# A change to a kernel

A Trainium2 kernel in raw Bass for eight cores. Each change is traced through the code before it is run; then its result is given, and at the end why.

## The inputs

From the reference program:

~~~python
kernel_name = 'mk_sandwich_d1_jaxref_1024_ee0b01'
def setup_inputs(seed: int = 0):
    np.random.seed(seed)
    _w = jnp.asarray
    def _L0_attn_setup():
        import jax, jax.numpy as jnp
        import numpy as np
        DIM = 1024
        def _circ_conv(x, key):
            D = x.shape[-1]
            return jnp.fft.irfft(jnp.fft.rfft(x, axis=-1) * jnp.fft.rfft(key), n=D, axis=-1)
        def _circ_corr(x, key):
            D = x.shape[-1]
            return jnp.fft.irfft(jnp.fft.rfft(x, axis=-1) * jnp.conj(jnp.fft.rfft(key)), n=D, axis=-1)
        key = jax.random.key(seed)
        k0, k1, k2 = jax.random.split(key, 3)
        B, T, D = (4, 2048, DIM)
        x = jax.random.normal(k0, (B, T, D), dtype=jnp.float32)
        bind_key = jax.random.normal(k1, (D,), dtype=jnp.float32) * 0.02
        unbind_key = jax.random.normal(k2, (D,), dtype=jnp.float32) * 0.02
        gate = jnp.ones((1,), dtype=jnp.float32)
        decay = jnp.asarray(0.9, dtype=jnp.float32)
        return {'x': x, 'bind_key': bind_key, 'unbind_key': unbind_key, 'gate': gate, 'decay': decay}
    _L0_attn_in = _L0_attn_setup()
    def _L0_ffn_setup():
        import jax, jax.numpy as jnp
        import numpy as np
        DIM = 1024
        HIDDEN = 3072
        SCALE = 1.0 / 127.0
        def _dequant(w_int, dtype):
            return w_int.astype(dtype) * jnp.asarray(SCALE, dtype)
        key = jax.random.key(seed)
        k_x, k_g, k_u, k_d = jax.random.split(key, 4)
        x = jax.random.normal(k_x, (4, 2048, DIM), dtype=jnp.float32)
        w_gate = jax.random.randint(k_g, (HIDDEN, DIM), -127, 128, dtype=jnp.int32)
        w_up = jax.random.randint(k_u, (HIDDEN, DIM), -127, 128, dtype=jnp.int32)
        w_down = jax.random.randint(k_d, (DIM, HIDDEN), -127, 128, dtype=jnp.int32)
        return {'x': x, 'w_gate': w_gate, 'w_up': w_up, 'w_down': w_down}
    _L0_ffn_in = _L0_ffn_setup()
    _d = {
        "L0_attn_x": _L0_attn_in["x"],
        "L0_attn_bind_key": _L0_attn_in["bind_key"],
        "L0_attn_unbind_key": _L0_attn_in["unbind_key"],
        "L0_attn_gate": _L0_attn_in["gate"],
        "L0_attn_decay": _L0_attn_in["decay"],
        "L0_ffn_w_gate": _L0_ffn_in["w_gate"],
        "L0_ffn_w_up": _L0_ffn_in["w_up"],
        "L0_ffn_w_down": _L0_ffn_in["w_down"],
    }
    _x0 = _d["L0_attn_x"]
    _d["L0_attn_x"] = jax.random.normal(jax.random.fold_in(jax.random.key(seed), 1), (8, 2048, 1024), dtype=_x0.dtype)
    del _x0
    return _d
~~~

## The kernel

This version passes the check below. Parts that the changes do not touch are left out, as marked.

~~~python
import itertools
import numpy as np
from contextlib import ExitStack
import concourse.bass as bass
import concourse.mybir as mybir
from concourse.bass_utils import run_bass_kernel_spmd
F32 = mybir.dt.float32
F16 = mybir.dt.float16
BF16 = mybir.dt.bfloat16
I32 = mybir.dt.int32
AF = mybir.ActivationFunctionType
ALU = mybir.AluOpType
TN = 16
ND = 8
NH = 24
NSLOT = 4
EPS = 1e-5
INV_D = 1.0 / 1024.0
INV127 = 1.0 / 127.0
UPS = INV127 * INV127
SLOTS = [(e, c) for c in range(2) for e in range(NSLOT)] + [(e, c) for e in range(NSLOT, 16) for c in range(2)]
UP_END = {e: max(n for n, (f, c) in enumerate(SLOTS) if f == e) for e in range(16)}
SCAN = {16 + 24 * (ch - 2) + d: (ch, d) for ch in (2, 3) for d in range(ND)}
RETR = {25 + 24 * (t // 4 - 2) + 4 * (t % 4) - (t == 15): t for t in range(8, 16)}
X1 = {s + 2: t for s, t in RETR.items()}
LN2 = {s + 3: t for s, t in RETR.items()}
STAT = {16 + 2 * i: 12 + i for i in range(4)}
XHAT = {24 + 4 * i: 12 + i for i in range(4)}
FOLD = {26 + 4 * i: 12 + i for i in range(4)}
TSUM = {41 + 2 * i: i for i in range(4)}
X2 = {s + 4: t for s, t in RETR.items() if t < 14}
TURN = {s + 7 + (t == 12): t for s, t in RETR.items() if t < 14}
X2T2 = {s + 8: t for s, t in RETR.items() if t < 13}
ORD_OUT = [tuple(t for j in range(4) for t in (8 * hf + 4 + j, 8 * hf + j)) for hf in range(2)]
class Sig:
    def __init__(self, sem, step, at, counting):
        self.sem, self.step, self.at, self.n, self.counting = sem, step, at, 0, counting
    def up(self, *item):
        self.n += self.step
        self.at[item] = self.n
        return self.sem, self.step
    def __getitem__(self, item):
        item = item if isinstance(item, tuple) else (item,)
        return self.sem, self.at.get(item, self.step) if self.counting else self.at[item]
def build_nc():
    at = {}
    program(at, True)
    return program(at, False)
def wslot(e):
    return e % 4 if e < 12 else e % 3
def wprev(e):
    return max((f for f in range(e) if wslot(f) == wslot(e)), default=None)
def program(at, counting):
    nc = bass.Bass("TRN2", target_bir_lowering=False)
    xin = nc.dram_tensor("xin", [TN, 128, 1024], F32, kind="ExternalInput")
    hki = nc.dram_tensor("hki", [128, 789], F32, kind="ExternalInput")
    csti = nc.dram_tensor("csti", [128, 256], F16, kind="ExternalInput")
    csei = nc.dram_tensor("csei", [128, 384], F16, kind="ExternalInput")
    cspi = nc.dram_tensor("cspi", [128, 512], F16, kind="ExternalInput")
    idni = nc.dram_tensor("idni", [128, 128], F16, kind="ExternalInput")
    scai = nc.dram_tensor("scai", [128, 2], F32, kind="ExternalInput")
    wgu = nc.dram_tensor("wgu", [NH, 128, 2048], I32, kind="ExternalInput")
    wdt = nc.dram_tensor("wdt", [128, NH * 1024], I32, kind="ExternalInput")
    xsp = nc.dram_tensor("xsp", [TN, 128, 1024], F32)
    out = nc.dram_tensor("out", [TN, 128, 1024], F32, kind="ExternalOutput")
    es = ExitStack()
    def sig(name, step=1):
        return Sig(es.enter_context(nc.semaphore("s_" + name)), step, at.setdefault(name, {}), counting)
    def dsig(name):
        return sig(name, 16)
    top = [16512]
    def sbuf(name, cols, dt, nbytes, off=None):
        if off is None:
            off = top[0]
            top[0] += (nbytes + 31) // 32 * 32
        return nc.alloc_sbuf_tensor_at(name, [128, cols], dt, offset=off), off
    X, XOFF = [], []
# ... lines 78 to 83 left out
    HOFF = [h0 + 2048 * e for e in range(NH)]
    WD, WDOFF = sbuf("wd", NH * 1024, F16, NH * 2048)
    WGU, WOFF = [], []
# ... lines 87 to 90 left out
    V, VOFF = [], []
# ... lines 92 to 96 left out
    SIL = [sbuf(f"sil{i}", 512, F16, 1024)[0] for i in range(2)]
    G, GOFF = sbuf("g", 1408, BF16, 2816)
    PW, _ = sbuf("pw", 512, F32, 2048)
    L, _ = sbuf("l", 512, F16, 1024)
    IDN, _ = sbuf("idn", 128, F16, 256)
    STA, _ = sbuf("sta", 12 * 8, F32, 48 * 8)
    MV, _ = sbuf("mv", 2 * TN, F32, 8 * TN)
# ... lines 104 to 106 left out
    Z, NHF, ONCE, HG = col("z", 1), col("nhf", 1), col("once", 1), col("hg", 1)
# ... lines 108 to 110 left out
    MA, TA, MB, TB, GF = col("ma"), col("ta"), col("mb"), col("tb"), col("gf")
    assert top[0] <= 229368, top[0]
    LF, _ = sbuf("lf", 512, F32, 2048, HOFF[0])
    CST, _ = sbuf("cst", 256, F16, 512, HOFF[1])
    CSE, _ = sbuf("cse", 384, F16, 768, HOFF[1] + 512)
    HKF, _ = sbuf("hkf", 789, F32, 3156, HOFF[2])
    WARM, _ = sbuf("warm", 512, BF16, 1024, HOFF[5])
    HK, _ = sbuf("hk", 789, BF16, 1578, HOFF[8])
    CSP, _ = sbuf("csp", 512, F16, 1024, HOFF[9])
    WGU.append(sbuf("wgu3", 2048, F16, 4096, HOFF[12])[0])
    XH = [[sbuf(f"xh{c}_{i}", 1024, F16, 2048, HOFF[b + i])[0] for i in range(4)] for c, b in enumerate((20, 12, 20, 20))]
    ZT = [sbuf(f"zt{c}", 4096, BF16, 8192, HOFF[b])[0] for c, b in enumerate((16, 8, 16, 16))]
    XT = [sbuf(f"xt{i}", 1024, F16, 2048, HOFF[14 + i])[0] for i in range(2)]
    G32, _ = sbuf("g32", 1024, F32, 4096, WDOFF + 5 * 8192)
    GP, _ = sbuf("gp", 896, BF16, 1792, WDOFF + 5 * 8192 + 4096)
    GM, _ = sbuf("gm", 896, BF16, 1792, WDOFF + 5 * 8192 + 4096 + 1792)
    G2, _ = sbuf("g2", 1024, F32, 4096, WDOFF + 4 * 8192)
    JNK = [sbuf(f"jnk{i}", 1024, BF16, 2048, HOFF[6 + i])[0] for i in range(2)]
# ... lines 129 to 132 left out
    WP = [[sbuf(f"wp{i}{j}", 2048, F16, 4096, o)[0] for j, o in enumerate(oo)]
          for i, oo in enumerate(((XOFF[0], XOFF[1]), (XOFF[2], XOFF[3]), (XOFF[7], HOFF[22])))]
    WPH, _ = sbuf("wph", 8192, F16, 16384, HOFF[16])
    WS = [[sbuf(f"ws{i}{j}", 1536, F16, 3072, XOFF[4] + 6144 * i + 3072 * j)[0] for j in range(2)] for i in range(2)]
    HALL1, _ = sbuf("hall1", 22 * 1024, F16, 22 * 2048, HOFF[0])
    HTOP, _ = sbuf("htop", 2 * 1024, F16, 2 * 2048, XOFF[2])
    WA = [[sbuf(f"wa{k}{j}", 2048, F16, 4096, o)[0] for j, o in enumerate(oo)]
          for k, oo in ((8, (WDOFF + 4 * 8192, WDOFF + 4 * 8192 + 4096)), (9, (HOFF[20], WOFF[1])),
                        (10, (XOFF[7], HOFF[22])), (11, (WOFF[2], WOFF[0])))]
    TA_ = [sbuf(f"ta{i}", 2048, F16, 4096, XOFF[i])[0] for i in range(4)]
    TS = (dict(zip((5, 6, 7, 4), ((TA_[0], 512, 0), (TA_[1], 512, 0), (TA_[2], 512, 0), (TA_[3], 512, 0)))),
# ... lines 144 to 146 left out
    SILP = SIL + [sbuf(f"silp{i}", 512, F16, 1024, VOFF[1] + 2048 + 1024 * i)[0] for i in range(2)]
# ... lines 148 to 151 left out
    SH = [[sbuf(f"sh{i}{j}", 1536, F16, 3072, o)[0] for j, o in enumerate(oo)]
          for i, oo in enumerate(((XOFF[7], XOFF[6] + 1024, WOFF[2]), (XOFF[0], XOFF[0] + 3072, XOFF[3]),
                                  (XOFF[4], XOFF[4] + 3072, XOFF[4] + 6144)))]
    XR = [None] * TN
    for t, o in zip(ORD_OUT[0][0:4] + ORD_OUT[1], XOFF[0:4] + XOFF[8:12] + WOFF + [XOFF[7]]):
        XR[t] = sbuf(f"xr{t}", 1024, F32, 4096, o)[0]
    HR = [sbuf(f"hr{i}", 4096, F32, 16384, HOFF[8 * i])[0] for i in range(3)]
    HRP = {6: (0, 0), 2: (1, 256), 7: (1, 0), 3: (2, 256)}
    ps = lambda n, cols, dt: es.enter_context(nc.psum_tensor(n, [128, cols], dt))
    PA, PB, PC = ps("pa", 1024, F32), ps("pb", 1024, F32), ps("pc", 1024, F32)
    PS = ps("psc", 512, F32)
    PT = ps("pt", 1024, F16)
    SR = [PA[:, 0:512], PA[:, 512:1024], PS[:], PC[:, 0:512], PC[:, 512:1024]]
    RP = [PB, PC]
# ... lines 166 to 175 left out
    gate_done, up_done, block_done, down_done, prod_done = (sig(n) for n in ("gate", "up", "block", "down", "prod"))
    v_const, bn_done, stat_done, zt_v, s8_done, v_half = (sig(n) for n in ("vconst", "bn", "stat", "ztv", "s8", "vhalf"))
    v_done, x1_done, x2t_v, folded, fold_strip = (sig(n) for n in ("v", "x1", "x2tv", "fold", "gfold"))
    h_done, token_sum, part_done, fin_done = (sig(n) for n in ("h", "tsum", "part", "fin"))
# ... lines 180 to 184 left out
    def zt0(d):
        return zt_v[0, d] if d in (0, 3, 4) else zt_a[0, d]
    def wcol(hf, k, j, col, n):
        if (hf, k) == (1, 2):
            o = 1024 * (4 * j + col // 512) + col % 512
            return WPH[:, o:o + n]
        return (WP[k % 3] if hf else WA[k - 8])[j][:, col:col + n]
    PAIRS = ((8, 9, 10, 11), tuple(range(12)))
    PAIR_BANKS, pair_free, DB, db_free = [{}, {}], {}, [], {}
    ring = ["pc", "pc1", "ps", "pa0", "pa1", "pb0", "pb1"]
    last = {"pc": v_done[15, 1], "pc1": v_done[15, 1], "ps": zt_v[3, 5], "pa0": silu_done[30], "pa1": h_done[30],
            "pb0": silu_done[31], "pb1": h_done[31]}
    for hf in range(2):
# ... lines 198 to 213 left out
    BK = {"pa0": PA[:, 0:512], "pa1": PA[:, 512:1024], "pb0": PB[:, 0:512], "pb1": PB[:, 512:1024],
          "pc": PC[:, 0:512], "pc1": PC[:, 512:1024], "ps": PS[:]}
    GU = ((PA, "pa0", "pa1"), (PB, "pb0", "pb1"))
# ... lines 217 to 219 left out
    def x2_buf(t):
        return X2S2[t % 2] if t >= 8 else X2S1 if t % 2 else X2S
    def hcol(hf, f, col, n):
        ten, f = (HTOP, f - 22) if hf and f >= 22 else ((HALL, HALL1)[hf], f)
        return ten[:, 1024 * f + col:1024 * f + col + n]
    def x2n(c, d, i=None):
        if i is None:
            return X2N[:].rearrange("p (i c d t) -> p i c d t", c=2, d=ND, t=128)[:, :, c, d, :]
        o = 2048 * i + 1024 * c + 128 * d
        return X2N[:, o:o + 512].rearrange("p (d t) -> p d t", d=4)
    def tw(p, q):
        if p in (1, 2, 3, 7):
            row, c = {1: (0, 0), 2: (1, 0), 3: (1, 512), 7: (0, 512)}[p]
            return WD[:].rearrange("p (k r c) -> p k r c", r=2, c=1024)[:, 4 * q:4 * q + 4, row, c:c + 512]
        ten, o = (TW1, 2048 * q) if p == 5 else (TW2[q], 0) if p == 6 else (TW4, 2048 * q)
        return ten[:, o:o + 2048].rearrange("p (k c) -> p k c", c=512)
    def xr(t, lo=0, hi=1024):
        if t in HRP:
            i, o = HRP[t]
            return HR[i][:].rearrange("p (b c) -> p b c", c=512)[:, :, o:o + 128]
        return XR[t][:, lo:hi]
    def dram3(t, ap):
        return ap[t, :, :].rearrange("p (b c) -> p b c", c=128) if t in HRP else ap[t, :, :]
    def tensor_program(e):
        free = {}
        def scan_group(ch, d, bank, wait):
            if wait:
                e.wait_ge(*wait)
            for sg in range(4):
                i = e.matmul(bank[:, 128 * sg:512], XH[ch][sg][:, 128 * d:128 * d + 128], L[:, 0:512 - 128 * sg],
                             start=(sg == 0), stop=(sg == 3), skip_group_check=True)
            i.then_inc(*scanned.up(ch, d))
        def key_products(fc):
            if fc == 0:
                e.wait_ge(*v_const["hk"])
            for a in range(ND):
                i = e.matmul(PC[:, 512 * fc:512 * fc + 512], HK[:, 135 * fc + a:135 * fc + a + 128],
                             HK[:, 270 + a:270 + a + 512], start=(a == 0), stop=(a == ND - 1))
            i.then_inc(*key_done.up(fc))
        def scan_first():
            e.wait_ge(*v_const["l"])
            e.wait_ge(*xh_a[0])
            e.wait_ge(*xh_p[0])
            for d in range(ND):
                i = e.matmul(PA[:, 128 * d:128 * d + 128], XH[0][0][:, 128 * d:128 * d + 128], L[:, 0:128],
                             start=True, stop=True)
            i.then_inc(*zf_done.up())
        def scan_next(d, wait, first=False):
            if wait:
                e.wait_ge(*wait)
            if first:
                e.wait_ge(*a_const["l2"])
            for sg in range(4):
                if first and sg:
                    for w in ((xh_p[1],), (xh_a[2],), (xh_a[3], xh_p[3]))[sg - 1]:
                        e.wait_ge(*w)
                lo, off = (0, 128) if sg == 0 else (128 * sg - 128, 0)
                i = e.matmul(SR[d % 5][:, lo:384], XH[0][sg][:, 128 * d:128 * d + 128], L[:, off:off + 384 - lo],
                             start=(sg == 0), stop=(sg == 3), skip_group_check=True)
            i.then_inc(*scanned.up(0, d))
        def retrieve(t, fc, wait=None):
            pair = RP[t % 2]
            ch, j = t // 4, t % 4
            if wait:
                e.wait_ge(*wait)
            for a in range(ND):
                if fc == 0 and t == 0 and a in (0, 4):
                    e.wait_ge(*(zt_v["first"] if a == 0 else zt_a["first"]))
                if fc == 0 and t == 1:
                    e.wait_ge(*zt0(a))
                if fc == 0 and t == 5 and a in (0, 3, 5):
                    e.wait_ge(*zt_v[1, a])
                off = (512 * fc - 128 * a) % 1024
                i = e.matmul(pair[:, 512 * fc:512 * fc + 512], ZT[ch][:, 512 * a + 128 * j:512 * a + 128 * j + 128],
                             G[:, off:off + 512], start=(a == 0), stop=(a == ND - 1))
            i.then_inc(*retrieved.up(t, fc))
        def retrieve_folded(t):
            ch, j = t // 4, t % 4
            e.wait_ge(*(v_done[t - 1, 1] if t % 4 else zt_v[ch, 7]))
            if t == 8:
                e.wait_ge(*fold_strip["gp"])
                e.wait_ge(*fold_strip["gm"])
            for a in range(ND):
                g, off, lo = (GP, 384 - 128 * a, 0) if a < 4 else (GM, 896 - 128 * a, 512)
                i = e.matmul(PC[:, lo:lo + 512], ZT[ch][:, 512 * a + 128 * j:512 * a + 128 * j + 128],
                             g[:, off:off + 512], start=(a % 4 == 0), stop=(a % 4 == 3))
            i.then_inc(*retrieved.up(t, 1))
        def turn(t, *waits):
            e.wait_ge(*x2_done[t])
            for w in waits:
                e.wait_ge(*w)
            for d in range(ND):
                i = e.transpose(PT[:, 128 * d:128 * d + 128], x2_buf(t)[:, 128 * d:128 * d + 128], IDN[:])
            i.then_inc(*turned.up(t))
        def gate_up(n, half):
            f, c = SLOTS[n]
            ten, k0, k1 = GU[n % 2]
            if half == 0 and (c == 0 or n >= 8):
                e.wait_ge(*w_in[wslot(f)][f])
            if n == 0 and half == 0:
                e.wait_ge(*x2t_a[0])
                e.wait_ge(*x2t_v[3])
            if n == 4 and half == 0:
                e.wait_ge(*x2t_v[6])
                e.wait_ge(*x2t_a[7])
            if n >= 2:
                e.wait_ge(*(h_done[n - 2] if half else silu_done[n - 2]))
            else:
                e.wait_ge(*((zt_v[1, 6] if half == 0 else zt_v[1, 7]) if n == 0 else v_done[6]))
            for d in range(ND):
                i = e.matmul(ten[:, 512 * half:512 * half + 512], WGU[wslot(f)][:, 1024 * half + 128 * d:1024 * half + 128 * d + 128],
                             X2T[:, 1024 * d + 512 * c:1024 * d + 512 * c + 512], start=(d == 0), stop=(d == ND - 1))
            i.then_inc(*(up_done if half else gate_done).up(n))
        e.wait_ge(*v_const["warm"])
        for _ in range(28):
            e.matmul(PB[:, 0:512], WARM[:, 0:128], WARM[:], start=True, stop=True)
        key_products(0)
        scan_first()
        key_products(1)
        e.wait_ge(*v_const["gr"])
        e.wait_ge(*a_const["g", 1])
        retrieve(0, 0)
        retrieve(0, 1)
        scan_next(0, zt_v["first"], first=True)
        scan_next(2, None)
        scan_next(1, zt_a["first"])
        scan_next(5, zt0(0))
        scan_next(7, zt0(2))
        scan_next(3, v_const["g32"])
        scan_next(4, None)
        scan_next(6, zt0(1))
        retrieve(1, 0, zt0(4))
        retrieve(1, 1)
        retrieve(2, 0, v_done[0])
        retrieve(2, 1)
        for w in (xh_a[4], xh_p[5], xh_a[6], xh_a[7]):
            e.wait_ge(*w)
        scan_group(1, 2, SR[2], zt0(7))
        scan_group(1, 0, SR[0], zt0(5))
        scan_group(1, 1, SR[1], zt0(6))
        retrieve(3, 0, v_done[1])
        retrieve(3, 1)
        scan_group(1, 5, SR[2], zt_v[1, 2])
        scan_group(1, 3, SR[0], zt_v[1, 0])
        scan_group(1, 4, SR[1], zt_v[1, 1])
        turn(0, idn_in[0])
        scan_group(1, 6, SR[0], zt_v[1, 3])
        scan_group(1, 7, SR[1], zt_v[1, 4])
        retrieve(5, 0, v_done[3])
        retrieve(5, 1)
# ... lines 370 to 389 left out
        SB = (PC[:, 0:512], PC[:, 512:1024], PS)
        for s in range(16, 64):
            gate_up(s // 2, s % 2)
            if s in SCAN:
                ch, d = SCAN[s]
                if d == 0:
# ... lines 396 to 398 left out
                    else:
                        for w in (v_done[11, 1], folded[15]):
                            e.wait_ge(*w)
                scan_group(ch, d, SB[d % 3], zt_v[ch, d - 3] if d >= 3 else zt_v[1, 5] if ch == 2 else zt_v[2, 5])
            if s in RETR:
                retrieve_folded(RETR[s])
            if s in TURN:
                turn(TURN[s], x2t_a[TURN[s] - 1])
        def block(hf, k, m, p, key, first, last):
            S = WS[k % 2][m]
            raw = {1: (0, 0), 2: (0, 512), 4: (1, 512), 7: (1, 0)}.get(p)
            col = {5: 0, 6: 512, 3: 1024}.get(p)
            def moving(d):
                if hf and p in (1, 2, 3, 5):
                    r, c = {1: (0, 0), 2: (1, 0), 3: (1, 1), 5: (0, 1)}[p]
                    return x2n(c, 4 * r + d)
                ten, step, at = {1: (X2T, 1024, 0), 2: (X2T, 1024, 4096), 3: (X2T, 1024, 4608)}.get(p) or TS[hf][p]
                return ten[:, step * d + at:step * d + at + 512]
            for d in range(4):
                w = S[:, col + 128 * d:col + 128 * d + 128] if raw is None else wcol(hf, k, raw[0], 1024 * m + raw[1] + 128 * d, 128)
                i = e.matmul(BK[key], w, moving(d), start=(first and d == 0), stop=(last and d == 3), skip_group_check=True)
            i.then_inc(*block_done.up(hf, k, m, p))
        def pair(hf, k):
# ... lines 422 to 435 left out
            block(hf, k, 0, 2, a0, False, True)
            if hf == 0 and k in (9, 10):
                turn(5 + k, x2t_a[4 + k])
            e.wait_ge(*weight_sum[hf, k, 1, 4])
# ... lines 440 to 462 left out
        def product(hf, j, p, key, first, last, lo=0, hi=512, ks=range(NH // 2)):
            for k in ks:
                if p in (5, 6, 3):
                    w = SH[hf * (1 + j % 2)][(5, 6, 3).index(p)][:, 128 * k:128 * k + 128]
                else:
                    row, c = {1: (0, 0), 2: (1, 0), 4: (1, 512), 7: (0, 512)}[p]
                    w = hcol(hf, 2 * k + row, c + 128 * j, 128)
                if j < 2 and p == 1 and k == NH // 2 - 1:
                    e.wait_ge(*part_done[hf, 11, "h", 0])
                if hf == 0 and j == 0 and p in (1, 2) and k % 2 == 0:
                    e.wait_ge(*wd_in[k // 2][0])
                i = e.matmul(BK[key][:, 0:256] if lo else BK[key][:, 0:hi], w, tw(p, k // 4)[:, k % 4, lo:hi],
                             start=(first and k == 0), stop=(last and k == NH // 2 - 1), skip_group_check=True)
            if ks[-1] == NH // 2 - 1:
                i.then_inc(*prod_done.up(hf, j, p, lo))
        def p1(hf, j, ks=range(12)):
            if j == 0:
                e.wait_ge(*part_done[hf, 10, "h", 2])
            e.wait_ge(*db_free[hf, j, "a"])
            product(hf, j, 1, DB[hf][j]["a"], True, False, ks=ks)
        def p2(hf, j, ks=range(12)):
            if j == 0:
                e.wait_ge(*part_done[hf, 11, "h", 3])
            e.wait_ge(*down_copy[hf, j, "p1"])
            product(hf, j, 2, DB[hf][j]["a"], False, True, ks=ks)
        def p5(hf, j):
            if (hf, j) == (0, 0):
                e.wait_ge(*down_sum[5, 2])
            e.wait_ge(*h_sum[hf, j, 1, 1])
            e.wait_ge(*db_free[hf, j, "c"])
            product(hf, j, 5, DB[hf][j]["c"], True, False)
        def p6(hf, j):
            if (hf, j) == (0, 0):
                e.wait_ge(*down_sum[6, 2])
            e.wait_ge(*h_sum[hf, j, 1, 2])
            e.wait_ge(*down_copy[hf, j, "p1"])
            product(hf, j, 6, DB[hf][j]["b"], False, False)
        def p7(hf, j):
            if (hf, j) == (0, 0):
                e.wait_ge(*down_sum[7, 2])
            e.wait_ge(*h_sum[hf, j, 1, 3])
            e.wait_ge(*down_copy[hf, j, "u2"])
            product(hf, j, 7, DB[hf][j]["b"], False, False)
        def p4(hf, j):
            if (hf, j) == (0, 0):
                e.wait_ge(*down_sum[4, 2])
            e.wait_ge(*down_copy[hf, j, "u3"])
            product(hf, j, 4, DB[hf][j]["b"], False, True)
        def p3(hf, j):
            e.wait_ge(*h_sum[hf, j, 1, 4])
            e.wait_ge(*c_done[hf, j, "c", 1 if (hf, j) == (1, 3) else 0])
            if (hf, j) == (1, 3):
                product(hf, j, 3, DB[hf][j]["c"], False, True, 0, 256)
                product(hf, j, 3, DB[hf][j]["d"], False, True, 256, 512)
            else:
                product(hf, j, 3, DB[hf][j]["c"], False, True)
        def down(hf):
            half = range(6), range(6, 12)
            p1(hf, 0); p1(hf, 1); p2(hf, 0); p5(hf, 0); p6(hf, 0); p2(hf, 1, half[0]); p7(hf, 0); p2(hf, 1, half[1]); p4(hf, 0); p3(hf, 0)
            p5(hf, 1); p6(hf, 1); p1(hf, 2); p7(hf, 1); p2(hf, 2); p4(hf, 1); p3(hf, 1)
            p5(hf, 2); p6(hf, 2); p1(hf, 3, half[0]); p7(hf, 2); p1(hf, 3, half[1]); p4(hf, 2); p3(hf, 2)
            p5(hf, 3); p6(hf, 3); p2(hf, 3, half[0]); p7(hf, 3); p2(hf, 3, half[1]); p4(hf, 3); p3(hf, 3)
        free.update(pc=v_done[15, 1], pc1=v_done[15, 1], ps=zt_v[3, 5],
                    pa0=silu_done[30], pa1=h_done[30], pb0=silu_done[31], pb1=h_done[31])
        for k in PAIRS[0]:
# ... lines 528 to 533 left out
    def vector_program(e):
        def stats(t):
            e.wait_ge(*x_in[t][0])
            s = STA[:, 12 * (t % 8):12 * (t % 8) + 12]
            e.bn_stats(s[:, 0:6], X[t][:, 0:512])
            e.bn_stats(s[:, 6:12], X[t][:, 512:1024]).then_inc(*bn_done.up(t))
            e.wait_ge(*bn_done[t])
            e.bn_aggr(MV[:, 2 * t:2 * t + 2], s).then_inc(*stat_done.up(t))
        def next_out(d):
            e.wait_ge(*scanned[0, d])
            e.tensor_copy(ZT[0][:, 512 * d + 128:512 * d + 512], SR[d % 5][:, 0:384]).then_inc(*zt_v.up(0, d))
        def v_add(t):
            e.wait_ge(*retrieved[t, 1])
            e.wait_ge(*rows["nb1", t])
            if t >= 2:
                e.wait_ge(*x1_done[t - 2])
            e.scalar_tensor_tensor(V[t % 2][:], X[t][:], R1[:, t:t + 1], RP[t % 2][:], ALU.mult, ALU.add,
                                   accum_out=SV[:, t:t + 1]).then_inc(*v_done.up(t))
        def x1_add(t):
            e.wait_ge(*rows["r2", t])
            e.scalar_tensor_tensor(X[t][:], V[t % 2][:], R2[:, t:t + 1], X[t][:], ALU.mult, ALU.add,
                                   accum_out=SX[:, t:t + 1]).then_inc(*x1_done.up(t))
        def scan_out(ch, d, bank):
            e.wait_ge(*scanned[ch, d])
            e.scalar_tensor_tensor(ZT[ch][:, 512 * d:512 * d + 512], PW[:], S8[:, d:d + 1], bank[:],
                                   ALU.mult, ALU.add).then_inc(*zt_v.up(ch, d))
        def last_token(ch):
            e.tensor_copy(S8[:].rearrange("p (d o) -> p d o", o=1),
                          ZT[ch][:].rearrange("p (d t) -> p d t", d=ND)[:, :, 511:512]).then_inc(*s8_done.up(ch))
        def x2t_out(t):
            e.wait_ge(*turned[t])
            e.tensor_copy(x2t3[:, :, 128 * t:128 * t + 128], pt3).then_inc(*x2t_v.up(t))
        def fold(t):
            e.wait_ge(*(xh_a if t == 9 else xh_p)[t])
            dst, src = XH[t // 4][t % 4], XT[t % 2]
            e.tensor_tensor(dst[:, 0:512], src[:, 0:512], src[:, 512:1024], ALU.add)
            e.tensor_tensor(dst[:, 512:1024], src[:, 0:512], src[:, 512:1024], ALU.subtract).then_inc(*folded.up(t))
        def h_out(n):
            f, c = SLOTS[n]
            e.wait_ge(*silu_done[n])
            e.wait_ge(*up_done[n])
            e.scalar_tensor_tensor(hcol(0, f, 512 * c, 512), SIL[n % 2][:], UPS, GU[n % 2][0][:, 512:1024],
                                   ALU.mult, ALU.mult).then_inc(*h_done.up(n))
        def strip_fold():
            e.wait_ge(*v_const["g32"])
            e.tensor_tensor(G2[:, 0:512], G32[:, 0:512], G32[:, 512:1024], ALU.add).then_inc(*fold_strip.up("sum"))
            e.tensor_tensor(G2[:, 512:1024], G32[:, 0:512], G32[:, 512:1024], ALU.subtract).then_inc(*fold_strip.up("diff"))
            e.wait_ge(*a_const["gp"])
            e.tensor_copy(GP[:, 0:384], GP[:, 512:896]).then_inc(*fold_strip.up("gp"))
            e.wait_ge(*a_const["gm"])
            e.tensor_scalar(GM[:, 0:384], GM[:, 512:896], -1.0, None, ALU.mult).then_inc(*fold_strip.up("gm"))
        def v_folded(t):
            v, r1 = V[t % 2], R1[:, t:t + 1]
            e.wait_ge(*x1_done[t - 2])
            e.wait_ge(*retrieved[t, 1])
            e.wait_ge(*rows["nb1", t])
            for i, lo in enumerate((0, 512)):
                e.scalar_tensor_tensor(v[:, lo:lo + 512], X[t][:, lo:lo + 512], r1, PC[:, 0:512],
                                       ALU.mult, ALU.add).then_inc(*v_half.up(t, i))
            for i, (lo, s, acc) in enumerate(((0, 1.0, SV), (512, -1.0, SW))):
                e.wait_ge(*v_half[t, i])
                e.scalar_tensor_tensor(v[:, lo:lo + 512], PC[:, 512:1024], s, v[:, lo:lo + 512], ALU.mult, ALU.add,
                                       accum_out=acc[:, t:t + 1]).then_inc(*v_done.up(t, i))
        def token_sums(hf, i, last=False):
            def blk(r, c):
                return x2n(c, 4 * r, i) if hf else x2t3[:, 4 * r:4 * r + 4, 512 * c + 128 * i:512 * c + 128 * i + 128]
            def tv(p):
                if hf == 1 and p == 5:
                    return blk(0, 1)
                return TS[hf][p][0][:].rearrange("p (d t) -> p d t", d=4)[:, :, 128 * i:128 * i + 128]
            if last:
                e.tensor_tensor(tv(4), blk(1, 0), tv(6), ALU.subtract).then_inc(*token_sum.up(hf, i, 4))
                return
            e.tensor_tensor(tv(7), blk(1, 1), blk(0, 1), ALU.subtract).then_inc(*token_sum.up(hf, i, 1))
            e.wait_ge(*token_sum[hf, i, 1])
            e.tensor_tensor(tv(5), blk(0, 1), blk(0, 0), ALU.subtract).then_inc(*token_sum.up(hf, i, 2))
            e.wait_ge(*token_sum[hf, i, 2])
            e.tensor_tensor(tv(6), blk(1, 1), tv(5), ALU.subtract).then_inc(*token_sum.up(hf, i, 3))
            e.wait_ge(*token_sum[hf, i, 3])
            if hf == 0:
                e.tensor_tensor(tv(4), blk(1, 0), tv(6), ALU.subtract).then_inc(*token_sum.up(hf, i, 4))
        e.memset(WARM[:], 0.0).then_inc(*v_const.up("warm"))
        e.memset(Z[:], 0.0).then_inc(*v_const.up("z"))
        stats(0)
        e.wait_ge(*hk_in[0])
        e.tensor_copy(HK[:], HKF[:]).then_inc(*v_const.up("hk"))
        e.wait_ge(*a_const["lf"])
        e.tensor_tensor(L[:, 0:128], LF[:, 0:128], CST[:, 128:256], ALU.mult).then_inc(*v_const.up("l"))
        stats(1)
        e.wait_ge(*zf_done[()])
        e.tensor_copy(zt3[:, 0:4, 0:128], PA[:].rearrange("p (d t) -> p d t", d=ND)[:, 0:4, :]).then_inc(*zt_v.up("first"))
        e.wait_ge(*a_const["g", 0])
        e.tensor_copy(G[:, 1024:1408], G[:, 0:384]).then_inc(*v_const.up("gr"))
        stats(2)
        stats(3)
        e.wait_ge(*a_const["g", 1])
        e.tensor_copy(G32[:], PC[:]).then_inc(*v_const.up("g32"))
        stats(4)
        stats(5)
        next_out(0)
        stats(7)
        next_out(3)
        next_out(4)
        stats(6)
        e.wait_ge(*zt_a[0, 7])
        e.wait_ge(*zt_v[0, 4])
        last_token(0)
        v_add(0)
        stats(8)
        v_add(1)
        x1_add(0)
        v_add(2)
        x1_add(1)
        e.wait_ge(*a_const["pw"])
        e.wait_ge(*s8_done[0])
        scan_out(1, 1, SR[1]); scan_out(1, 2, SR[2]); scan_out(1, 0, SR[0])
        v_add(3)
        scan_out(1, 4, SR[1]); scan_out(1, 3, SR[0])
        x1_add(2)
        scan_out(1, 6, SR[0]); scan_out(1, 7, SR[1]); scan_out(1, 5, SR[2])
        e.wait_ge(*zt_v[1, 5])
        last_token(1)
        e.wait_ge(*s8_done[1])
        e.tensor_tensor(S8B[:, 0:4], S8[:, 0:4], S8[:, 4:8], ALU.add).then_inc(*s8_done.up("sum"))
        e.tensor_tensor(S8B[:, 4:8], S8[:, 0:4], S8[:, 4:8], ALU.subtract).then_inc(*s8_done.up("diff"))
        e.wait_ge(*s8_done["diff"])
        e.tensor_copy(S8[:], S8B[:]).then_inc(*s8_done.up("folded"))
        x1_add(3)
        x2t_out(1)
        v_add(5)
        stats(10)
        v_add(4)
        x1_add(5)
        x2t_out(2)
        x1_add(4)
        x2t_out(3)
        v_add(6)
        v_add(7)
        stats(11)
        stats(9)
        x1_add(6)
        x1_add(7)
        x2t_out(4)
        h_out(0)
        x2t_out(5)
        x2t_out(6)
        h_out(1); h_out(2); h_out(3)
        strip_fold()
        h_out(4)
        fold(11)
        h_out(5)
        fold(8)
        h_out(6)
        fold(9)
        h_out(7)
        fold(10)
        SB = (PC[:, 0:512], PC[:, 512:1024], PS)
        for s in range(16, 64):
            if s % 2:
                h_out(s // 2)
            if s in SCAN:
                ch, d = SCAN[s]
                if d == 0:
                    e.wait_ge(*s8_done["folded" if ch == 2 else 2])
                scan_out(ch, d, SB[d % 3])
                if (ch, d) == (2, 7):
                    e.wait_ge(*zt_v[2, 7])
                    last_token(2)
            if s in X1:
                x1_add(X1[s])
            if s in RETR:
                v_folded(RETR[s])
            if s in STAT:
                stats(STAT[s])
            if s in FOLD:
                fold(FOLD[s])
            if s in TSUM:
                if s == 41:
                    for t in range(4):
                        e.wait_ge(*spilled[t][0])
                token_sums(0, TSUM[s])
        def part(hf, k, name, m, dst, bank, src):
            e.tensor_tensor(dst, BK[bank], src[:], ALU.add).then_inc(*part_done.up(hf, k, name, m))
        def h_part(hf, k, i, r, c, src):
            e.wait_ge(*silu_part[hf, k, i])
            e.scalar_tensor_tensor(hcol(hf, 2 * k + r, 512 * c, 512), SILP[i][:], UPS, src,
                                   ALU.mult, ALU.mult).then_inc(*part_done.up(hf, k, "h", i))
        def pair(hf, k):
            (a0, b0, c0), (a1, b1, c1) = PAIR_BANKS[hf][k]
            e.wait_ge(*block_done[hf, k, 1, 2])
            if hf == 1 and k == 0:
                e.wait_ge(*prod_done[0, 3, 4, 0])
                e.wait_ge(*stored[6][0])
            if hf == 1 and k == 4:
                e.wait_ge(*stored[2][0])
                e.wait_ge(*stored[7][0])
            if hf == 1 and k == 8:
                e.wait_ge(*stored[3][0])
            h_part(hf, k, 0, 0, 0, BK[a1])
# ... lines 733 to 746 left out
        def add_back(t, cols=((0, 1024),)):
            for i, (lo, hi) in enumerate(cols):
                e.wait_ge(*y_done[t, i if len(cols) > 1 else 1])
                if i == 0:
                    e.wait_ge(*rows["gf", t])
                    e.wait_ge(*x_back[t][0])
                v = V[t % 8 < 4][:, lo:hi]
                if t in HRP:
                    v = v.rearrange("p (b c) -> p b c", c=128)
                e.scalar_tensor_tensor(xr(t, lo, hi), v, GF[:, t:t + 1], xr(t, lo, hi),
                                       ALU.subtract, ALU.add).then_inc(*fin_done.up(t, i))
# ... lines 758 to 813 left out
        def row_stats(hf, j, t, i, n, src):
            s = STA[:, 12 * j + (48 if t % 8 >= 4 else 0):][:, 0:6 * n]
            e.bn_stats(s[:, 6 * i:6 * i + 6], src).then_inc(*bn_done.up("y", t, i))
            if i == n - 1:
                e.wait_ge(*bn_done["y", t, i])
                e.bn_aggr(MV[:, 2 * t:2 * t + 2], s).then_inc(*stat_done.up("y", t))
                if t == 11:
                    e.wait_ge(*stat_done["y", t])
                    e.tensor_scalar(R1[:, t:t + 1], MV[:, 2 * t + 1:2 * t + 2], EPS, None, ALU.add).then_inc(*stat_done.up("eps"))
        def tile_pair(hf, j):
# ... lines 824 to 862 left out
            if more:
                h_sums(hf, j + 1, 0, (4,))
                h_sums(hf, j + 1, 1, (4,))
            if hf == 0 and j < 2:
                for i in (2 * j, 2 * j + 1):
                    token_sums(1, i)
# ... lines 869 to 899 left out
    def scalar_program(e):
        def xhat(t, lo=0, hi=1024):
            e.wait_ge(*rows["nb1", t])
            dst = XH[t // 4][t % 4] if t < 8 else XT[t % 2]
            e.activation(dst[:, lo:hi], X[t][:, lo:hi], AF.Identity, bias=NB1[:, t:t + 1],
                         scale=R1[:, t:t + 1]).then_inc(*xh_a.up(t))
        def gate_strip(fc):
            e.wait_ge(*key_done[fc])
            e.activation(G[:, 512 * fc:512 * fc + 512], PC[:, 512 * fc:512 * fc + 512], AF.Identity, bias=0.0,
                         scale=SCA[:, 1:2]).then_inc(*a_const.up("g", fc))
        def next_out(d):
            e.wait_ge(*scanned[0, d])
            e.activation(ZT[0][:, 512 * d + 128:512 * d + 512], SR[d % 5][:, 0:384], AF.Identity, bias=0.0,
                         scale=1.0).then_inc(*zt_a.up(0, d))
        def square(t):
            e.wait_ge(*(v_done[t] if t < 8 else v_done[t, 1]))
            j = next(turns) if t < 8 else 2
            if junk_last[j]:
                e.wait_ge(*junk_last[j])
            e.activation(JNK[j][:], V[t % 2][:], AF.Square, bias=NB1[:, t:t + 1], scale=1.0,
                         accum_out=SQV[:, t:t + 1]).then_inc(*sq_done.up(t))
            junk_last[j] = sq_done[t]
        def square_x(t):
            e.wait_ge(*x1_done[t])
            j = next(turns) if t < 8 else 2
            if junk_last[j]:
                e.wait_ge(*junk_last[j])
            e.activation(JNK[j][:], X[t][:], AF.Square, bias=MV[:, 2 * t:2 * t + 1], scale=-1.0,
                         accum_out=SQX[:, t:t + 1]).then_inc(*sqx_done.up(t))
            junk_last[j] = sqx_done[t]
        turns = itertools.cycle((0, 1))
        junk_last = [None, None, None]
        def x2_scale(t, *waits):
            e.wait_ge(*rows["nb3", t])
            for w in waits:
                e.wait_ge(*w)
            e.activation(x2_buf(t)[:], X[t][:], AF.Identity, bias=NB3[:, t:t + 1],
                         scale=R3[:, t:t + 1]).then_inc(*x2_done.up(t))
        def x2t_out(t):
            e.wait_ge(*turned[t])
            if t < 8:
                dst = x2t3[:, :, 128 * t:128 * t + 128]
            else:
                o = 2048 * (t % 4) + 1024 * (t // 4 - 2)
                dst = X2N[:, o:o + 1024].rearrange("p (d t) -> p d t", d=ND)
                e.wait_ge(*spilled[8 + t % 4][0])
            e.activation(dst, pt3, AF.Identity, bias=0.0, scale=1.0).then_inc(*x2t_a.up(t))
        def silu(n):
            e.wait_ge(*gate_done[n])
            if n >= 2:
                e.wait_ge(*h_done[n - 2])
            e.activation(SIL[n % 2][:], GU[n % 2][0][:, 0:512], AF.Silu, bias=Z[:],
                         scale=INV127).then_inc(*silu_done.up(n))
# ... lines 953 to 974 left out
        e.activation(PW[:], CSP[:], AF.Exp, bias=0.0, scale=LND[:]).then_inc(*a_const.up("pw"))
        next_out(2)
        next_out(1)
        xhat(4)
        next_out(5)
        next_out(6)
        next_out(7)
        xhat(7)
        square(0)
# ... lines 984 to 1026 left out
        for s in range(16, 64):
            if s % 2 == 0:
                silu(s // 2)
            if s in LN2 and s < 63:
                square_x(LN2[s])
            if s in X2:
# ... lines 1033 to 1041 left out
        def pair(hf, k):
            (a0, b0, c0), (a1, b1, c1) = PAIR_BANKS[hf][k]
            first = k == PAIRS[hf][0]
            def copy(name, m, dst, bank):
                e.activation(dst, BK[bank], AF.Identity, bias=0.0, scale=1.0).then_inc(*pair_copy.up(hf, k, name, m))
            def seed(m, a, b):
                e.wait_ge(*block_done[hf, k, m, 1])
                e.wait_ge(*pair_free[hf, k, b])
                copy("p1", m, BK[b], a)
            def silu_of(i, src):
                if not first:
                    e.wait_ge(*part_done[hf, k - 1, "h", i])
                elif hf == 0 and i < 2:
                    e.wait_ge(*h_done[30 + i])
                elif hf == 1:
                    e.wait_ge(*(part_done[0, 11, "h", i] if i < 2 else fin_done[3, 0]))
                e.activation(SILP[i][:], src, AF.Silu, bias=Z[:], scale=INV127).then_inc(*silu_part.up(hf, k, i))
            if first and hf:
                scale_row(0, 3, 7)
            seed(0, a0, b0)
            if first and hf:
                scale_row(0, 3, 3)
            elif first:
                square_x(15)
            seed(1, a1, b1)
            for m, b in ((0, b0), (1, b1)):
# ... lines 1068 to 1072 left out
                else:
                    e.wait_ge(*(c_done[0, 3, "c", 0] if hf else zt_v[3, 5]))
                copy("u2", m, U2[m][:], b)
            e.wait_ge(*block_done[hf, k, 0, 2])
            silu_of(0, BK[a0])
            for m, b in ((0, b0), (1, b1)):
# ... lines 1079 to 1085 left out
                copy("u3", m, U3[m][:], b)
            if hf == 0 and k < 11:
                x2t_out(5 + k)
            e.wait_ge(*part_done[hf, k, "c22", 0])
            silu_of(1, U3[0][:])
            e.wait_ge(*block_done[hf, k, 0, 4])
            silu_of(3, BK[b0])
            if hf == 0 and k < 10:
                x2_scale(6 + k, turned[4 + k])
            e.wait_ge(*part_done[hf, k, "c12", 0])
            silu_of(2, U2[0][:])
        def copy(name, hf, j, dst, src):
            e.activation(dst, src, AF.Identity, bias=0.0, scale=1.0).then_inc(*down_copy.up(hf, j, name))
        def seed_down(hf, j):
            e.wait_ge(*prod_done[hf, j, 1, 0])
            e.wait_ge(*db_free[hf, j, "b"])
            copy("p1", hf, j, BK[DB[hf][j]["b"]], BK[DB[hf][j]["a"]])
        def keep_u2(hf, j):
            e.wait_ge(*prod_done[hf, j, 6, 0])
            e.wait_ge(*(c_done[hf, j - 1, "c", 0] if j else silu_part[hf, 11, 2]))
            copy("u2", hf, j, U2[0][:], BK[DB[hf][j]["b"]])
        def keep_u3(hf, j):
            e.wait_ge(*prod_done[hf, j, 7, 0])
            e.wait_ge(*(y_done[8 * hf + 3 + j, 1] if j else silu_part[hf, 11, 1]))
            copy("u3", hf, j, U3[0][:], BK[DB[hf][j]["b"]])
        def scale_row(hf, j, t):
            a, b, c = (BK[DB[hf][j][n]] for n in "abc")
            e.wait_ge(*rows["r1y", t])
            e.wait_ge(*(fin_done[t - 1, 0] if j else part_done[hf, 11, "h", 2]))
            pieces = [(0, 512, b), (512, 1024, U3[0][:])] if t % 8 >= 4 else [(0, 512, a), (512, 1024, c)]
            if t == 11:
                pieces[1:] = [(512, 768, c[:, 0:256]), (768, 1024, BK[DB[hf][j]["d"]][:, 0:256])]
            for i, (lo, hi, src) in enumerate(pieces):
                e.activation(V[t % 8 < 4][:, lo:hi], src, AF.Identity, bias=0.0, scale=R1[:, t:t + 1]).then_inc(*y_done.up(t, i))
        def down(hf):
            ta, tb = 8 * hf, 8 * hf + 4
            seed_down(hf, 0); seed_down(hf, 1)
            keep_u2(hf, 0); keep_u3(hf, 0); scale_row(hf, 0, tb)
            keep_u2(hf, 1); scale_row(hf, 0, ta); seed_down(hf, 2); keep_u3(hf, 1); scale_row(hf, 1, tb + 1)
            keep_u2(hf, 2); scale_row(hf, 1, ta + 1); keep_u3(hf, 2); seed_down(hf, 3); scale_row(hf, 2, tb + 2)
            keep_u2(hf, 3); scale_row(hf, 2, ta + 2); keep_u3(hf, 3)
            if hf:
                scale_row(hf, 3, tb + 3); scale_row(hf, 3, ta + 3)
# ... lines 1129 to 1136 left out
    def gpsimd_program(e):
        def row(name, t, dst, src, s1, s2, op0, op1):
            e.tensor_scalar(dst[:, t:t + 1], src, s1, s2, op0, op1).then_inc(*rows.up(name, t))
        def power(name, t, dst):
            e.wait_ge(*rows[name + "a", t])
            e.tensor_tensor(dst[:, t:t + 1], dst[:, t:t + 1], NHF[:], ALU.pow).then_inc(*rows.up(name, t))
        def ln1_rows(t):
            e.wait_ge(*stat_done[t])
            row("r1a", t, R1, MV[:, 2 * t + 1:2 * t + 2], EPS, 1.0, ALU.add, ALU.mult)
            power("r1", t, R1)
            e.wait_ge(*rows["r1", t])
            row("nb1", t, NB1, MV[:, 2 * t:2 * t + 1], R1[:, t:t + 1], -1.0, ALU.mult, ALU.mult)
        def xhat(t, lo=0, hi=1024):
            e.wait_ge(*rows["nb1", t])
            dst = XH[t // 4][t % 4] if t < 8 else XT[t % 2]
            e.tensor_scalar(dst[:, lo:hi], X[t][:, lo:hi], R1[:, t:t + 1], NB1[:, t:t + 1], ALU.mult,
                            ALU.add).then_inc(*xh_p.up(t))
        def v_sum(t):
            e.wait_ge(*v_done[t, 1])
            e.tensor_tensor(SV[:, t:t + 1], SV[:, t:t + 1], SW[:, t:t + 1], ALU.add).then_inc(*rows.up("sv", t))
            e.wait_ge(*rows["sv", t])
        def lna_first(t):
            if t < 8:
                e.wait_ge(*v_done[t])
            row("ma", t, MA, SV[:, t:t + 1], INV_D, NB1[:, t:t + 1], ALU.mult, ALU.add)
            e.wait_ge(*rows["ma", t])
            row("ta", t, TA, MA[:, t:t + 1], MA[:, t:t + 1], EPS, ALU.mult, ALU.subtract)
        def lna_last(t):
            e.wait_ge(*sq_done[t])
            e.wait_ge(*rows["ta", t])
            row("r2a", t, R2, SQV[:, t:t + 1], INV_D, TA[:, t:t + 1], ALU.mult, ALU.subtract)
            power("r2", t, R2)
        def ln2_first(t):
            e.wait_ge(*x1_done[t])
            row("mb", t, MB, SX[:, t:t + 1], INV_D, MV[:, 2 * t:2 * t + 1], ALU.mult, ALU.subtract)
            e.wait_ge(*rows["mb", t])
            row("tb", t, TB, MB[:, t:t + 1], MB[:, t:t + 1], EPS, ALU.mult, ALU.subtract)
        def ln2_last(t):
            e.wait_ge(*sqx_done[t])
            e.wait_ge(*rows["tb", t])
            row("r3a", t, R3, SQX[:, t:t + 1], INV_D, TB[:, t:t + 1], ALU.mult, ALU.subtract)
            power("r3", t, R3)
            e.wait_ge(*rows["r3", t])
            row("nb3", t, NB3, SX[:, t:t + 1], -INV_D, R3[:, t:t + 1], ALU.mult, ALU.mult)
        def c2_row(t):
            row("nc2", t, NC2, SV[:, t:t + 1], INV_D, R2[:, t:t + 1], ALU.mult, ALU.mult)
        def load_w(f, *waits):
            if wprev(f) is not None:
                e.wait_ge(*up_done[UP_END[wprev(f)]])
            for w in waits:
                e.wait_ge(*w)
            e.dma_start(out=WGU[wslot(f)][:], in_=wgu[f, :, :]).then_inc(*w_in[wslot(f)].up(f))
        def load_wd(i):
            e.dma_start(out=WD[:, 4096 * i:4096 * i + 4096], in_=wdt[:, 4096 * i:4096 * i + 4096]).then_inc(*wd_in[i].up(0))
        def load_pair(hf, k, j, *waits):
            for w in waits:
                e.wait_ge(*w)
            if hf and k >= 3 and j == 0:
                e.wait_ge(*block_done[1, k - 3, 1, 3])
            if (hf, k) == (1, 2):
                dst = WPH[:].rearrange("p (b c) -> p b c", c=1024)[:, 4 * j:4 * j + 4, 0:512]
                src = wgu[2 * k + j, :, :].rearrange("p (b c) -> p b c", c=512)
            else:
                dst, src = (WP[k % 3] if hf else WA[k - 8])[j][:], wgu[2 * k + j, :, :]
            e.dma_start(out=dst, in_=src).then_inc(*wp_in[hf, k % 3, j].up(hf, k))
        def weight_sums(hf, k, m, *waits):
            S = WS[k % 2][m]
# ... lines 1204 to 1272 left out
        for s in range(16, 64):
            f, c = SLOTS[s // 2]
            if s % 2 and c:
                for g in range(8, 16):
                    if wprev(g) == f:
# ... lines 1278 to 1319 left out
        def down(t):
            e.wait_ge(*stat_done["y", t])
            if t == 11:
                e.wait_ge(*stat_done["eps"])
                e.tensor_tensor(R1[:, t:t + 1], R1[:, t:t + 1], NHF[:], ALU.pow).then_inc(*rows.up("r1y", t))
            else:
                row("r1ya", t, R1, MV[:, 2 * t + 1:2 * t + 2], EPS, 1.0, ALU.add, ALU.mult)
                power("r1y", t, R1)
            e.wait_ge(*rows["r1y", t])
            row("gf", t, GF, MV[:, 2 * t:2 * t + 1], R1[:, t:t + 1], NC2[:, t:t + 1], ALU.mult, ALU.add)
# ... lines 1330 to 1370 left out
        def back(t):
            e.wait_ge(*spilled[t][0])
            e.dma_start(out=xr(t), in_=dram3(t, xsp)).then_inc(*x_back[t].up(0))
        def store(t):
            for j, (lo, hi) in enumerate(((0, 512), (512, 768)) if t == 11 else ((0, 1024),)):
                e.wait_ge(*fin_done[t, j])
                dst = out[t, :, lo:hi] if t == 11 else dram3(t, out)
                e.dma_start(out=dst, in_=xr(t, lo, hi)).then_inc(*stored[t].up(j))
# ... lines 1379 to 1398 left out
        def _(e):
            sync_program(e)
        @block.gpsimd
        def _(e):
            gpsimd_program(e)
        @block.vector
        def _(e):
            vector_program(e)
        @block.scalar
        def _(e):
            scalar_program(e)
        @block.tensor
        def _(e):
            tensor_program(e)
# ... lines 1413 to 1450 left out
~~~

## The check

Each version is built for the chip and then run in the instruction-level simulator with its race detector on. The run must end, and the outputs must be finite and agree with the reference within bounds. A version can fail by a data race, a semaphore race, a deadlock, NaN or inf, wrong values, a read of memory that it has not written, or a refusal by the build. The simulator fills memory that was never written with NaN and refuses most reads of bytes that still belong to an earlier tile. The race detector takes semaphore waits and drains, with what follows from them, as order. Queue order serves between TensorE's matmuls and transposes, except in the row-tile case below; on another engine it does not order a compute instruction's write after an earlier compute instruction's read, whatever the distance. It also counts as data races, when nothing orders them, two engines on one PSUM bank and 32-partition quadrant, reads included; two matmuls from different row tiles of one tiling mode into one bank and quadrant; and two Pool instructions in which different Q7 cores both read or both write the same 16 partitions, the cores being counted from each operand's start partition. A wait on an engine's compute instruction covers its earlier compute instructions. Most reads of SBUF or PSUM bytes last written under another tensor's name are refused, padding included.

## Change 1, to the kernel above

~~~diff
--- before.py
+++ after.py
@@ -629,8 +629,8 @@
         e.wait_ge(*a_const["g", 1])
         e.tensor_copy(G32[:], PC[:]).then_inc(*v_const.up("g32"))
         stats(4)
+        next_out(0)
         stats(5)
-        next_out(0)
         stats(7)
         next_out(3)
         next_out(4)
@@ -643,15 +643,15 @@
         v_add(1)
         x1_add(0)
         v_add(2)
-        x1_add(1)
         e.wait_ge(*a_const["pw"])
         e.wait_ge(*s8_done[0])
-        scan_out(1, 1, SR[1]); scan_out(1, 2, SR[2]); scan_out(1, 0, SR[0])
+        scan_out(1, 2, SR[2]); scan_out(1, 0, SR[0]); scan_out(1, 1, SR[1])
+        x1_add(1)
         v_add(3)
-        scan_out(1, 4, SR[1]); scan_out(1, 3, SR[0])
+        scan_out(1, 3, SR[0]); scan_out(1, 4, SR[1]); scan_out(1, 5, SR[2])
         x1_add(2)
-        scan_out(1, 6, SR[0]); scan_out(1, 7, SR[1]); scan_out(1, 5, SR[2])
-        e.wait_ge(*zt_v[1, 5])
+        scan_out(1, 6, SR[0]); scan_out(1, 7, SR[1])
+        e.wait_ge(*zt_v[1, 7])
         last_token(1)
         e.wait_ge(*s8_done[1])
         e.tensor_tensor(S8B[:, 0:4], S8[:, 0:4], S8[:, 4:8], ALU.add).then_inc(*s8_done.up("sum"))
~~~

### Trace

1. The diff, hunk by hunk.
 - Hunk 1: `next_out(0)` moves ahead of `stats(5)`. It touches SR[0] (PA low), ZT[0], `scanned[0,0]`, `zt_v`, and X[5]/STA through `stats(5)`.
 - Hunk 2a: `x1_add(1)` moves behind the first three scan_outs (X[1], V[1], `x1_done`).
 - Hunk 2b: chunk 1 scan_outs go from order 1,2,0 / 4,3 / 6,7,5 to 2,0,1 / 3,4,5 / 6,7 (SR[0..2], ZT[1], S8, `zt_v`).
 - Hunk 2c: the wait before `last_token(1)` goes from `zt_v[1, 5]` to `zt_v[1, 7]`.

2. Hunk 1. Can `next_out(0)` starve `stats(5)`? It waits `scanned[0, 0]`, whose group waits `a_const["l2"]`, `xh_p[1]`, `xh_a[2]`, `xh_a[3]`, `xh_p[3]`. Those rest on rows from stats 1 to 3, all issued earlier. The Pool's order of rows lies in omitted lines, so a queue there that takes row 5 before `xhat(3)` cannot be excluded or assumed. The `zt_v` order stays "first", 0, 3, 4 and the stats order stays 4, 5, 7, 6, so no count shifts.

3. Hunk 2a. `x1_add(1)` now follows scan_out(1,2), (1,0), (1,1). Is there a loop? Those need the tensor groups (1,2), (1,0), (1,1), which wait `zt0(7)`, `zt0(5)`, `zt0(6)` and the x-hat rows 4 to 7; `retrieve(2, 0, v_done[0])` precedes them. No printed wait there needs `x1_done[1]`; ScalarE lines 984 to 1026 are omitted. V[1]: `v_add(3)` writes it after `e.wait_ge(*x1_done[t - 2])`, that is `x1_done[1]`, which is still issued earlier. This closes on the printed lines.

4. Hunk 2b, banks. TensorE issues (1,2), (1,0), (1,1), then `retrieve(3)`, then (1,5), (1,3), (1,4), `turn(0)`, (1,6), (1,7), `retrieve(5)`. The bank reuse waits are `zt_v[1, 2]` for PS, `zt_v[1, 0]` and `zt_v[1, 3]` for PA low, `zt_v[1, 1]` and `zt_v[1, 4]` for PA high. Each names the scan_out that read that bank, so they hold in any order. No cycle appears: scan_out 3, 4, 5 need groups issued before `turn(0)`, and scan_out 6, 7 come after `x1_add(2)`, which waits only `rows["r2", 2]`. Later, `gate_up(0)` waits `zt_v[1, 6]` and `zt_v[1, 7]` for the PA halves, and chunk 2 waits `zt_v[1, 5]` for PS; these still name the last readers.

5. Hunk 2c. `last_token(1)` reads all eight columns of ZT[1] and overwrites S8. With base count c before chunk 1, the new values are 2:c+1, 0:c+2, 1:c+3, 3:c+4, 4:c+5, 5:c+6, 6:c+7, 7:c+8. Waiting c+8 covers all eight writes and their reads of S8. It is closed by the changed line itself.

6. Who else counts on the order of `zt_v`? `retrieve` has `if fc == 0 and t == 5 and a in (0, 3, 5): e.wait_ge(*zt_v[1, a])`, three waits for eight blocks. The old values are 1:c+1, 2:c+2, 0:c+3, 4:c+4, 3:c+5, 6:c+6, 7:c+7, 5:c+8, so waits 0, 3, 5 cover groups {0,1,2}, {3,4}, {5,6,7}.

7. With the new values: at a=0 the wait is c+2, which leaves block 1 (c+3) out. Is a=1 bare? TensorE has already passed `scan_group(1, 4, SR[1], zt_v[1, 1])`, c+3, so it is covered. At a=3 the wait is c+4; block 4 (c+5) is covered by `scan_group(1, 7, SR[1], zt_v[1, 4])`. At a=5 the wait is c+6, and a=6, a=7 read inside ZT[1] columns 3072 to 4095, whose writers signal c+7 and c+8.

8. Does another wait cover those two? `retrieve(5, 0, v_done[3])` names `v_add(3)`, issued before scan_out 3. `turn(0)` waits `x2_done[0]` and `idn_in`, before groups 6 and 7 are even issued. TensorE finishing those groups says nothing of VectorE's copy into ZT[1]. So matmuls a=6 and a=7 read bytes that scan_out(1,6) and (1,7) write, with no order between the engines. As the Trainium skill's architecture page says, engines run in parallel and meet only through semaphores.

9. How it shows: after c+6 VectorE still has `x1_add(2)`, 1024 columns wide, before scan_out(1,6), so the read probably lands first, on bytes of ZT[1] not yet written. Unwritten data or NaN may therefore also show.

10. Weighing: the missing order on ZT[1] blocks 6 and 7 holds on every schedule, while the unwritten read depends on timing. Hunk 1 and `x1_add(1)` leave only unseen-line doubts. The forecast is a data race between VectorE's writes of ZT[1] and `retrieve(5, 0)`.

Verdict before the run: it fails with a data race (chance of passing: 4 in 100).

### Result

The version read memory that it had not written, or went out of bounds.

~~~text
RuntimeError: Attempt to read data for sbuf tensor zt1_126 (id: 89) accessed memory that's uninitialized
~~~

## Trying a fix

Steps 7 to 9 found it: zt1_126 is ZT[1], and `retrieve(5, 0)` waits at a=5 for c+6 only, while blocks 6 and 7 signal c+7 and c+8. The repair waits for each block's own `zt_v[1, a]`, whatever the order of the scan_outs.

~~~diff
--- before.py
+++ after.py
@@ -288,5 +288,5 @@
                 if fc == 0 and t == 1:
                     e.wait_ge(*zt0(a))
-                if fc == 0 and t == 5 and a in (0, 3, 5):
+                if fc == 0 and t == 5:
                     e.wait_ge(*zt_v[1, a])
                 off = (512 * fc - 128 * a) % 1024
~~~

Every block of ZT[1] is now waited for before its matmul, a=6 by c+7 and a=7 by c+8. No cycle arises: scan_out(1,6) and (1,7) need groups issued before `retrieve(5, 0)` and `x1_add(2)`, which needs nothing from it. No count changes. The first run had already passed the first six scan_outs, so the moved `x1_add(1)` did not block. The remaining risk is a second fault in left-out lines that relied on the old order. Chance of passing: 90 in 100.

The patched version passed the check.

The pass bears out the missing waits and clears the reordering together with the patch; the patched version was not run on a chip. The patch cures the fault and gives up no part of the change. Its waits at `a` = 1, 2 and 4 add no order, since earlier waits already cover them. "The first run had already passed the first six scan_outs" is an inference: the message names no block.

## Why change 1 failed

The deciding rule is the check's: memory never written is not to be read. Before the change, output 5 came last, so the wait at `a` = 5 protected blocks 6 and 7 too. A chip would be harmed too: the architecture overview of the Trainium skill says engines run in parallel and meet only through semaphores, so the matmuls could take stale bytes.

The trace in hindsight. Steps 6 to 8 reached the cause, and their counts hold with c = 4. Step 10 chose the wrong symptom. It ranked "the missing order on ZT[1] blocks 6 and 7" first because "the unwritten read depends on timing", although step 9 had said "the read probably lands first". It was assumed without checking that the detector would speak before the read was refused.

The printed code allowed an estimate. After output 4 signals 9, TensorE has group (1,7), 1280 columns, and blocks 0 to 5, six times 512 columns. At the Trainium skill's warm matmul rate that is about 1.8 µs before block 6. VectorE has output 5, `x1_add(2)` and output 6, in all 2048 elements, at least 2.1 µs at one element per cycle (not run). The wait at `a` = 5 holds block 5 for output 5, but 1536 of those elements, about 1.6 µs, then still lie ahead, against one block of 512 columns.

On that estimate, if nothing such as `turn(0)` holds TensorE longer, the order is close, since output 6 itself starts after 1536 of the 2048 elements, at least 1.6 µs; if the read comes first, at that moment the block has no printed writer: blocks 6 and 7 lie in the last 2048 bytes of `zt1`.

To carry over. When a change reorders signals on one counting semaphore, recompute which buffers each surviving wait covers; if a first-use buffer falls out, compare the work left on both engines, because a read that arrives before the first write can show as unwritten memory rather than as a race.
